# A change to a kernel

A Trainium2 kernel in raw Bass. Each change is traced through the code before it is run; then its result is given, and at the end why.

## The inputs

From the reference program:

~~~python
kernel_name = 'mk_gnn_preln_d2_gnn_r8_3ab9ff'
~~~

The reference program's inputs, by name, type and shape:

~~~text
x: float32 [12500, 64]
src: int32 [400000]
dst: int32 [400000]
edge_attr_64: float32 [400000, 64]
edge_weight: float32 [400000]
L0_gnn_W: float32 [64, 64]
L0_gnn_b: float32 [64]
L1_gnn_global_attr: float32 [512, 64]
L1_gnn_W1: float32 [192, 64]
L1_gnn_b1: float32 [64]
L1_gnn_W2: float32 [64, 64]
L1_gnn_b2: float32 [64]
L1_gnn_W3: float32 [64, 64]
L1_gnn_b3: float32 [64]
L1_gnn_g1: float32 [64]
L1_gnn_bt1: float32 [64]
L1_gnn_g2: float32 [64]
L1_gnn_bt2: float32 [64]
L1_gnn_g3: float32 [64]
L1_gnn_bt3: float32 [64]
~~~

## The kernel

This version passes the check below. Parts that the changes do not touch are left out, as marked.

~~~python
import concourse.bass as bass
from concourse import mybir
from contextlib import ExitStack
N = 12500
E = 400000
D = 64
P = 128
B = -(-N // P)
LAST = N - (B - 1) * P
NPAD = B * P
T = 25
CH = P * T
C = E // CH
G = 5
GT = T // G
K = GT
R = NPAD + P
NG = 7
GB = B // NG
GC = GB * D
GP = GB // 2
COLS = B // 2 * P
BAD = P - LAST
HALF = GC // 2
EPS = 1e-5
assert C * CH == E and C % 2 == 1 and B % (2 * NG) == 0 and T % K == 0
def gnn_kernel(nc, x, src, dst, ea, ew, w0, b0, gattr, w1, b1, w2, b2, w3, b3, g1, bt1, g2, bt2, g3, bt3, out):
    f32, bf16, i32 = mybir.dt.float32, mybir.dt.bfloat16, mybir.dt.int32
    ALU, ACT, AX = mybir.AluOpType, mybir.ActivationFunctionType, mybir.AxisListType
    ds = bass.ds
    src_v = src.rearrange("(c t) -> c t", t=T)
    dst_v = dst.rearrange("(c t) -> c t", t=T)
    ew_v = ew.rearrange("(c t) -> c t", t=T)
    ea_v = ea.rearrange("(c t) d -> c (t d)", t=T)
    dst_chunks = dst.rearrange("(c e) -> c e", e=CH)
    h_tab = nc.dram_tensor("h_tab", [P, B * D], f32).ap()
    h_rows = h_tab.rearrange("p (b d) -> (p b) d", d=D)
    sum_tab = nc.dram_tensor("sum_tab", [K * R, D], f32).ap()
    span_d = nc.dram_tensor("span_d", [C, 4], i32).ap()
    base_d = nc.dram_tensor("base_d", [C, 1], f32).ap()
    ctx = ExitStack()
    with ctx:
        def sb(name, shape, dt=f32):
            return ctx.enter_context(nc.sbuf_tensor(name, shape, dt))
        def sem(name):
            return ctx.enter_context(nc.semaphore(name))
        X = sb("X", [P, B * D])
        acc = sb("acc", [P, (B + 1) * D])
        Rl = sb("Rl", [P, COLS])
        rows_sb = sb("rows_sb", [P, 6 * T * D])
        by_parity = rows_sb[:, :].rearrange("p (k q n) -> p k q n", k=3, q=2)
        ea_s = by_parity[:, 0]
# ... lines 53 to 55 left out
        hrow = Rl[:, 0:2 * GC].rearrange("p (q n) -> p q n", q=2)
        src_i = sb("src_i", [P, 2, T], i32)
        dst_i = sb("dst_i", [P, 2, T], i32)
        ew_s = sb("ew_s", [P, 2, T])
# ... lines 60 to 86 left out
        pid_f = sb("pid_f", [P, 1])
        pmod_i = sb("pmod_i", [P, 1], i32)
        pmod_f = sb("pmod_f", [P, 1])
        kmod = sb("kmod", [P, 1])
        spare_row = sb("spare_row", [P, 1])
        ident = sb("ident", [P, P])
        ident_b = sb("ident_b", [P, P], bf16)
        fold = sb("fold", [P, P])
        before = sb("before", [P, P])
        sel_i = Rl[0:2 * T, 0:T * P].bitcast(i32)
        sel = sb("sel", [2 * T, T * P], bf16)
        pw_i = sb("pw_i", [P, 1], i32)
        pw_b = sb("pw_b", [P, 1], i32)
        pw_h = sb("pw_h", [P, 1], bf16)
        pw_f = pw_b[:, :].bitcast(f32)
        thr = sb("thr", [P, 1])
        dst_all = rows_sb[0:C, 0:CH].bitcast(i32)
        mm_i = sb("mm_i", [P, 2], i32)
        mm_f = sb("mm_f", [P, 1])
        mm_s = sb("mm_s", [P, 2], i32)
        span_f = sb("span_f", [P, 4])
        span_i = sb("span_i", [P, 4], i32)
        base_f = sb("base_f", [P, 1])
        spans = sb("spans", [1, C * 4], i32)
        bases = sb("bases", [P, C])
        Wd = sb("Wd", [P, 5, P])
        w1c = sb("w1c", [D, P])
        gcol = sb("gcol", [D, 1])
        brow = sb("brow", [P, D])
        vecs = sb("vecs", [P, 9])
        Ws = sb("Ws", [P, P])
        hg = sb("hg", [P, 2, GC])
        xc = sb("xc", [P, 2, GC])
        sq = sb("sq", [P, 2, GC])
        tsum = sb("tsum", [P, GC])
        ve = sb("ve", [P, GC])
        hT = sb("hT", [P, 2, GC])
        ln_s = sb("ln_s", [P, GB])
        ln_m = sb("ln_m", [P, GB])
        ln_v = sb("ln_v", [P, 2, GB])
        ln_r = sb("ln_r", [P, 2, GB])
        ln_q = sb("ln_q", [P, GB])
        eps_t = sb("eps_t", [P, 1])
        rc = sb("rc", [P, B])
        st = sb("st", [P, 16])
        bias = sb("bias", [P, 3])
        PS = ctx.enter_context(nc.psum_tensor("PS", [P, 8 * 512], f32))
        def bank(n, width, parts_n=P):
            return PS[0:parts_n, n * 512:n * 512 + width]
# ... lines 136 to 142 left out
        T_all = PS[:, 0:GC]
        V_ps = [PS[:, 1024 + j * 128:1024 + (j + 1) * 128] for j in range(GP)]
        V_all = PS[:, 1024:1024 + GC]
        Z_ps = [bank(4, HALF), bank(5, HALF)]
        small_ps = bank(6, 8)
        s_in = sem("inputs_loaded")
        s_w = sem("weights_loaded")
        s_da = sem("dst_loaded")
        s_zero = sem("zeros_ready")
        s_tabz = sem("tables_zeroed")
        s_iota = sem("iotas_ready")
        s_const = sem("constants_ready")
        s_sp = sem("spans_in_sbuf")
        s_spo = sem("spans_stored")
        s_spl = sem("spans_loaded")
        s_nw = sem("window_counts_ready")
        s_cum = sem("windows_summed")
        s_xc = sem("centred")
        s_sq = sem("squared")
        s_var = sem("variance_ready")
        s_std = sem("deviation_ready")
        s_h = sem("h_ready")
        s_hTp = sem("h_transposed")
        s_hTs = sem("h_transposed_in_sbuf")
        s_Hp = sem("h_table_product")
        s_Hs = sem("h_table_rows_in_sbuf")
        s_Ho = [sem("h_table_stored_even"), sem("h_table_stored_odd")]
        s_ldA = [sem("edges_loaded_even"), sem("edges_loaded_odd")]
        s_ldB = [sem("dst_weights_loaded_even"), sem("dst_weights_loaded_odd")]
# ... lines 172 to 186 left out
        s_sidx = sem("scatter_rows_ready")
        s_pace = sem("pool_passed_a_wait")
        s_free = sem("scatter_slots_free")
        s_g = [sem("gathered_even"), sem("gathered_odd")]
        s_tab = [sem(f"table_{k}_added") for k in range(K)]
# ... lines 192 to 211 left out
        s_wr = sem("next_weights_ready")
        s_b1 = sem("first_bias_ready")
        s_y = sem("normed_ready")
        s_yT = sem("normed_transposed")
        s_o = sem("out_rows_ready")
        s_out = [sem("out_stored_even"), sem("out_stored_odd")]
        block = ctx.enter_context(nc.Block())
        @block.sync
        def _(sp):
            sp.dma_start(dst_all, dst_chunks).then_inc(s_da, 16)
            sp.wait_ge(s_zero, 1)
            sp.dma_start(X[:, 0:(B - 1) * D].rearrange("p (b d) -> p b d", d=D),
                         x[0:(B - 1) * P, :].rearrange("(b p) d -> p b d", p=P)).then_inc(s_in, 16)
            sp.dma_start(X[0:LAST, (B - 1) * D:B * D], x[(B - 1) * P:N, :]).then_inc(s_in, 16)
            for n, w in enumerate((w0, w1[0:D, :], w1[D:2 * D, :], w2, w3)):
                for o in (0, D):
                    sp.dma_start(Wd[o:o + D, n, o:o + D], w).then_inc(s_w, 16)
            with nc.allow_non_contiguous_dma(reason="columns of 64 values"):
                for n, v in enumerate((b1, b2, b3, g1, g2, g3, bt1, bt2, bt3)):
                    for o in (0, D):
                        sp.dma_start(vecs[o:o + D, n:n + 1], v.rearrange("(d o) -> d o", o=1)).then_inc(s_w, 16)
                sp.dma_start(gcol[:, :], gattr[0:1, :].rearrange("o d -> d o")).then_inc(s_w, 16)
            for o in (0, D):
                sp.dma_start(w1c[:, o:o + D], w1[2 * D:3 * D, :]).then_inc(s_w, 16)
            sp.dma_start(brow[:, :], b0.rearrange("(o d) -> o d", o=1).broadcast_to([P, D])).then_inc(s_w, 16)
            def load_edges(c, q):
                rows = ds(c * P, P)
                sp.dma_start(src_i[:, q, :], src_v[rows, :]).then_inc(s_ldA[q], 16)
                sp.dma_start(ea_s[:, q, :], ea_v[rows, :]).then_inc(s_ldA[q], 16)
            def load_dst(c, q):
                rows = ds(c * P, P)
                sp.dma_start(dst_i[:, q, :], dst_v[rows, :]).then_inc(s_ldB[q], 16)
                sp.dma_start(ew_s[:, q, :], ew_v[rows, :]).then_inc(s_ldB[q], 16)
            sp.wait_ge(s_nw, 1)
            load_edges(0, 0)
            load_dst(0, 0)
            load_edges(1, 1)
            sp.wait_ge(s_sp, 1)
            sp.dma_start(span_d, span_i[0:C, :]).then_inc(s_spo, 16)
            sp.dma_start(base_d, base_f[0:C, :]).then_inc(s_spo, 16)
            sp.wait_ge(s_spo, 32)
            sp.dma_start(spans[:, :], span_d.rearrange("(o c) f -> o (c f)", o=1)).then_inc(s_spl, 16)
            with nc.allow_non_contiguous_dma(reason="one row for all partitions"):
                sp.dma_start(bases[:, :], base_d.rearrange("(o c) f -> o (c f)", o=1).broadcast_to([P, C])).then_inc(s_spl, 16)
            for i in range(NG):
                sp.wait_ge(s_Hs, i + 2)
                sp.dma_start(h_tab[:, i * GC:(i + 1) * GC], hrow[:, i % 2, :]).then_inc(s_Ho[i % 2], 16)
            def load_next(c, q):
                sp.wait_ge(s_sidx, c - 1)
                load_edges(c, q)
                sp.wait_ge(s_win, c)
                load_dst(c - 1, 1 - q)
            with sp.Fori(0, (C - 3) // 2) as i:
                load_next(2 * i + 2, 0)
                load_next(2 * i + 3, 1)
            load_next(C - 1, 0)
            sp.wait_ge(s_win, C)
            load_dst(C - 1, 0)
            for k in range(K):
                sp.wait_ge(s_tab[k], 16 * G * C)
            tabs = sum_tab.rearrange("(k r) d -> k (r d)", k=K)[:, 0:NPAD * D].rearrange("k (p b d) -> p k (b d)", p=P, b=B)
            def load_tables(i, q):
                for k in range(K):
                    sp.dma_start(tg[:, q, k, :], tabs[:, k, ds(i * GC, GC)]).then_inc(s_tg[q], 16)
            sp.wait_ge(s_win, C + 2)
            load_tables(0, 0)
# ... lines 278 to 286 left out
            for i in range(NG):
                sp.wait_ge(s_o, i + 1)
                rows = tg[:, i % 2, 0, :].rearrange("p (b d) -> p b d", d=D)
                nb = GB if i < NG - 1 else GB - 1
                sp.dma_start(o_v[:, i * GB:i * GB + nb, :], rows[:, 0:nb, :]).then_inc(s_out[i % 2], 16)
            sp.dma_start(out[(B - 1) * P:N, :], tg[0:LAST, (NG - 1) % 2, 0, GC - D:GC]).then_inc(s_out[(NG - 1) % 2], 16)
            sp.wait_ge(s_out[0], 16 * 5)
            sp.wait_ge(s_out[1], 16 * 3)
        @block.gpsimd
        def _(pool):
            nc.gpsimd.iota(iota_i[:, :], pattern=[[1, P]], base=0, channel_multiplier=0)
            nc.gpsimd.iota(pid_i[:, :], pattern=[[0, 1]], base=0, channel_multiplier=1)
            nc.gpsimd.iota(pw_i[:, :], pattern=[[0, 1]], base=190, channel_multiplier=-1)
            nc.gpsimd.iota(sel_i, pattern=[[1, T], [0, P]], base=0, channel_multiplier=0).then_inc(s_iota, 1)
            pool.wait_ge(s_zero, 1)
            for k in range(K):
                pool.dma_start(sum_tab[k * R:(k + 1) * R, :].rearrange("(p b) d -> p (b d)", p=P),
                               acc[:, :]).then_inc(s_tabz, 16)
            pool.wait_ge(s_tabz, 16 * K)
            def scatter(c, q, first=False):
                pool.wait_ge(s_sidx, c + 1)
                pool.wait_ge(s_Us, G * (c + 1) + 2)
                for t in range(T):
                    k, g = t % K, t // K
                    if not (first and g == 0):
                        pool.wait_ge(s_tab[k], 16 * (G * c + g))
                        pool.sem_inc(s_pace, 1)
                    pool.indirect_dma_start(
                        out=sum_tab, out_offset=bass.IndirectOffsetOnAxis(ap=sidx[:, q, t:t + 1], axis=0),
                        in_=ust[:, q, t * D:(t + 1) * D], in_offset=None,
                        element_offset=k * R * D, compute_op=ALU.add).then_inc(s_tab[k], 16)
                    if t == K - 1 and not first:
                        pool.sem_inc(s_free, 1)
            def gather(c, q):
                pool.wait_ge(s_gidx, c + 1)
                pool.wait_ge(s_win, c + 1)
                pool.sem_inc(s_pace, 1)
                for t in range(T):
                    pool.indirect_dma_start(
                        out=gat[:, q, t * D:(t + 1) * D], out_offset=None, in_=h_rows,
                        in_offset=bass.IndirectOffsetOnAxis(ap=gidx[:, q, t:t + 1], axis=0)).then_inc(s_g[q], 16)
            scatter(0, 0, first=True)
            pool.wait_ge(s_Ho[0], 16 * 4)
            pool.wait_ge(s_Ho[1], 16 * 3)
            gather(0, 0)
            with pool.Fori(0, (C - 1) // 2) as i:
                gather(2 * i + 1, 1)
                scatter(2 * i + 1, 1)
                gather(2 * i + 2, 0)
                scatter(2 * i + 2, 0)
        @block.scalar
        def _(act):
            act.wait_ge(s_const, 1)
            def square(n, q):
                act.wait_ge(s_xc, n + 1)
                nc.scalar.activation(sq[:, q, :], xc[:, q, :], ACT.Square).then_inc(s_sq, 1)
            def deviation(n, q):
                act.wait_ge(s_var, n + 1)
                nc.scalar.activation(ln_r[:, q, :], ln_v[:, q, :], ACT.Sqrt, bias=eps_t[:, :], scale=1.0 / D).then_inc(s_std, 1)
            def transposed_h(n):
                act.wait_ge(s_hTp, n + 1)
                nc.scalar.copy(hT[:, 0, :], T_all).then_inc(s_hTs, 1)
            def table_step(i, q):
                square(i + 1, 1 - q)
                deviation(i, q)
                transposed_h(i)
            square(0, 0)
            with act.Fori(0, (NG - 1) // 2) as i:
                table_step(2 * i, 0)
                table_step(2 * i + 1, 1)
            deviation(NG - 1, 0)
            transposed_h(NG - 1)
            def round_messages(c, q):
                for k in range(3):
                    act.wait_ge(s_md, 3 * c + k + 1)
                    nc.scalar.copy(msg_p[:, :, k, :], gat[:, q, :].rearrange("p (t d) -> p t d", d=D)).then_inc(s_mr, 1)
            def stage(c, q, loads):
                act.wait_ge(s_ldA[q], loads)
                for k in range(3):
                    if k:
                        act.wait_ge(s_ed, 2 * c + k)
                    nc.scalar.copy(ea_p[:, k, :], ea_s[:, q, :]).then_inc(s_er, 1)
                act.wait_ge(s_free, c + 1)
                for g in range(G):
                    b = (q + g) % 2
                    act.wait_ge(s_U, G * c + g + 3)
                    nc.scalar.copy(ust[:, q, g * GT * D:(g + 1) * GT * D], u_ps[b])
                    nc.scalar.copy(pw_s[:, g * GT:(g + 1) * GT], pw_ps[b]).then_inc(s_Us, 1)
            stage(0, 0, 32)
            stage(1, 1, 32)
            with act.Fori(0, (C - 3) // 2) as i:
                round_messages(2 * i, 0)
                stage(2 * i + 2, 0, 32 * i + 64)
                round_messages(2 * i + 1, 1)
                stage(2 * i + 3, 1, 32 * i + 64)
            round_messages(C - 3, 0)
            stage(C - 1, 0, 32 * ((C + 1) // 2))
            round_messages(C - 2, 1)
            round_messages(C - 1, 0)
            act.wait_ge(s_b1, 1)
            def first_layer(i):
                transposed_h(i + NG)
                act.wait_ge(s_vTp, i + 2)
                nc.scalar.copy(hT[:, 1, :], V_all).then_inc(s_vTs, 1)
                for h in range(2):
                    act.wait_ge(s_z, 2 * i + h + 1)
                    nc.scalar.activation(Rl[:, ds(i * GC + h * HALF, HALF)], Z_ps[h], ACT.Relu,
                                         bias=bias[:, 0:1]).then_inc(s_r, 1)
            square(NG, 0)
            with act.Fori(0, (NG - 1) // 2) as i:
# ... lines 397 to 402 left out
            for n in range(3):
                if n:
                    act.wait_ge(s_wr, n)
                    with act.Fori(0, NG) as i:
                        for h in range(2):
                            act.wait_ge(s_z, 2 * NG * n + 2 * i + h + 1)
                            nc.scalar.activation(Rl[:, ds(i * GC + h * HALF, HALF)], Z_ps[h], ACT.Relu,
                                                 bias=bias[:, n:n + 1]).then_inc(s_r, 1)
                act.wait_ge(s_mean, n + 1)
                nc.scalar.activation(acc[:, 0:COLS - BAD], Rl[:, 0:COLS - BAD], ACT.Square, bias=st[:, 2:3],
                                     accum_out=st[:, 3:4])
                nc.scalar.activation(acc[0:D, COLS - BAD:COLS], Rl[0:D, COLS - BAD:COLS], ACT.Square,
                                     bias=st[0:D, 2:3], accum_out=st[0:D, 4:5]).then_inc(s_dev, 1)
                act.wait_ge(s_vs, n + 1)
                nc.scalar.activation(st[:, 7:8], st[:, 6:7], ACT.Sqrt, bias=eps_t[:, :], scale=1.0 / N).then_inc(s_sd, 1)
        @block.vector
        def _(dve):
            V = nc.vector
            def fence():
                V.drain()
            def by_block(a):
                return a.rearrange("p (b d) -> p b d", d=D)
# ... lines 425 to 430 left out
            V.memset(eps_t[:, :], EPS)
            V.drain().then_inc(s_zero, 1)
            dve.wait_ge(s_iota, 1)
            V.tensor_copy(iota_f[:, :], iota_i[:, :])
# ... lines 435 to 453 left out
            V.tensor_scalar(sel[:, :], sel_i, kmod[0:2 * T, :], None, ALU.is_equal)
            V.drain().then_inc(s_const, 1)
            V.drain().then_inc(s_U, 2)
            V.drain().then_inc(s_Us, 2)
            V.drain().then_inc(s_M, 2)
            V.drain().then_inc(s_cm, 2)
            V.drain().then_inc(s_cu, 1)
            V.drain().then_inc(s_free, 2)
            V.drain().then_inc(s_Sm, G)
            V.drain().then_inc(s_acc, 1)
            V.drain().then_inc(s_win, 2)
            V.drain().then_inc(s_Hs, 1)
            V.drain().then_inc(s_vTp, 1)
            dve.wait_ge(s_da, 16)
            V.tensor_reduce(mm_i[0:C, 0:1], dst_all, AX.X, ALU.min)
            V.tensor_reduce(mm_i[0:C, 1:2], dst_all, AX.X, ALU.max)
            fence()
            V.tensor_single_scalar(mm_s[0:C, :], mm_i[0:C, :], 7, ALU.arith_shift_right)
            V.memset(span_f[0:C, 3:4], 0.0)
            fence()
            V.tensor_copy(span_f[0:C, 0:1], mm_s[0:C, 0:1])
            V.tensor_copy(mm_f[0:C, :], mm_s[0:C, 1:2])
            fence()
            V.scalar_tensor_tensor(out=span_f[0:C, 1:2], in0=mm_f[0:C, :], scalar=1.0, in1=span_f[0:C, 0:1],
                                   op0=ALU.add, op1=ALU.subtract)
            V.tensor_scalar(base_f[0:C, :], span_f[0:C, 0:1], float(P), None, ALU.mult)
            V.drain().then_inc(s_nw, 1)
            dve.wait_ge(s_w, 16 * 32)
            dve.wait_ge(s_cum, 1)
            V.tensor_copy(span_f[0:C, 2:3], small_ps[0:C, 0:1])
            V.tensor_tensor(bias[:, 0:1], small_ps[:, 1:2], vecs[:, 0:1], ALU.add).then_inc(s_b1, 1)
            fence()
            V.tensor_copy(span_i[0:C, :], span_f[0:C, :]).then_inc(s_sp, 1)
            def centre(i, q, second=False):
                xg = X[:, ds(i * GC, GC)]
                if second:
                    V.tensor_tensor(xg, xg, acc[:, ds(i * GC, GC)], ALU.add)
                    fence()
                V.tensor_reduce(ln_s[:, :], by_block(xg), AX.X, ALU.add)
                fence()
                V.tensor_scalar(ln_m[:, :], ln_s[:, :], 1.0 / D, None, ALU.mult)
                fence()
                V.tensor_tensor(by_block(xc[:, q, :]), by_block(xg), ln_m[:, :].unsqueeze(2).broadcast_to([P, GB, D]),
                                ALU.subtract).then_inc(s_xc, 1)
            def normalise(n, q):
                dve.wait_ge(s_sq, n + 1)
                V.tensor_reduce(ln_v[:, q, :], by_block(sq[:, q, :]), AX.X, ALU.add).then_inc(s_var, 1)
                dve.wait_ge(s_std, n + 1)
                V.reciprocal(ln_q[:, :], ln_r[:, q, :])
                fence()
                V.scalar_tensor_tensor(out=by_block(hg[:, q, :]), in0=by_block(xc[:, q, :]), scalar=0.0,
                                       in1=ln_q[:, :].unsqueeze(2).broadcast_to([P, GB, D]),
                                       op0=ALU.max, op1=ALU.mult).then_inc(s_h, 1)
            def table_rows(i):
                dve.wait_ge(s_Hp, i + 1)
                if i >= 2:
                    dve.wait_ge(s_Ho[i % 2], 16 * (i // 2))
                V.tensor_tensor(by_block(hrow[:, i % 2, :]), by_block(V_all),
                                brow[:, :].unsqueeze(1).broadcast_to([P, GB, D]), ALU.add).then_inc(s_Hs, 1)
            dve.wait_ge(s_in, 32)
            centre(0, 0)
            for i in range(NG):
                if i + 1 < NG:
                    centre(i + 1, (i + 1) % 2)
                normalise(i, i % 2)
                if i:
                    table_rows(i - 1)
            table_rows(NG - 1)
            def prepare(c, q, loads):
                dve.wait_ge(s_ldA[q], loads)
                V.tensor_single_scalar(hi_i[:, :], src_i[:, q, :], 7, ALU.arith_shift_right)
                V.tensor_single_scalar(lo_i[:, :], src_i[:, q, :], P - 1, ALU.bitwise_and)
                fence()
                V.tensor_copy(hi_f[:, :], hi_i[:, :])
                V.tensor_copy(lo_f[:, :], lo_i[:, :])
                fence()
                V.tensor_scalar(parts[:, 0:T], hi_f[:, :], float(P), None, ALU.mult)
                V.tensor_copy(parts[:, T:2 * T], lo_f[:, :])
                V.scalar_tensor_tensor(out=src_f[:, :], in0=hi_f[:, :], scalar=float(P), in1=lo_f[:, :],
                                       op0=ALU.mult, op1=ALU.add)
                V.scalar_tensor_tensor(out=row_f[:, :], in0=lo_f[:, :], scalar=float(B), in1=hi_f[:, :],
                                       op0=ALU.mult, op1=ALU.add)
                V.drain().then_inc(s_parts, 1)
                V.tensor_copy(gidx[:, q, :], row_f[:, :]).then_inc(s_gidx, 1)
                for k in range(2):
                    dve.wait_ge(s_er, 3 * c + k + 1)
                    V.tensor_tensor(ea_s[:, q, :], ea_s[:, q, :], ea_p[:, k, :], ALU.subtract).then_inc(s_ed, 1)
                dve.wait_ge(s_pT, c + 1)
                V.tensor_copy(partsT[:, :], ptT_ps[0:2 * T, :]).then_inc(s_pTs, 1)
                for g in range(G):
                    b = (q + g) % 2
                    n = G * c + g
                    dve.wait_ge(s_cm, n + 1)
                    tiles = slice(g * GT, (g + 1) * GT)
                    V.tensor_tensor(oh_lo[:, b, :].rearrange("p (t i) -> p t i", i=P),
                                    iota_b[:, :].unsqueeze(1).broadcast_to([P, GT, P]),
                                    lo_f[:, tiles].unsqueeze(2).broadcast_to([P, GT, P]), ALU.is_equal)
                    V.tensor_tensor(oh_hi[:, b, :].rearrange("p (t i) -> p t i", i=B),
                                    iota_b[:, 0:B].unsqueeze(1).broadcast_to([P, GT, B]),
                                    hi_f[:, tiles].unsqueeze(2).broadcast_to([P, GT, B]), ALU.is_equal).then_inc(s_oh, 1)
                    dve.wait_ge(s_bc, n + 1)
                    dve.wait_ge(s_U, n + 1)
                    V.tensor_tensor(Mt[:, b, :].rearrange("p (t i) -> p t i", i=P),
                                    bc_ps[b].rearrange("p (t i) -> p t i", i=P),
                                    src_f[:, g * GT:(g + 1) * GT].unsqueeze(2).broadcast_to([P, GT, P]),
                                    ALU.is_equal).then_inc(s_M, 1)
                dve.wait_ge(s_cm, G * (c + 1) + 2)
                V.tensor_tensor(cnt[:, :], cnt[:, :], cnt_ps, ALU.add).then_inc(s_cu, 1)
                dve.wait_ge(s_Us, G * (c + 1) + 2)
                V.tensor_scalar(flag[:, :], pw_s[:, :], thr[:, :], None, ALU.is_lt)
                V.tensor_scalar(row_f[:, :], row_f[:, :], spare_row[:, :], None, ALU.subtract)
                fence()
                V.tensor_tensor(row_f[:, :], row_f[:, :], flag[:, :], ALU.mult)
                fence()
                dve.wait_ge(s_free, c + 1)
                V.tensor_scalar(sidx[:, q, :], row_f[:, :], spare_row[:, :], None, ALU.add).then_inc(s_sidx, 1)
            def windows(c, q, pairs):
                dve.wait_ge(s_ldB[q], 32 * pairs)
                dve.wait_ge(s_g[q], 16 * T * pairs)
                rows = gat[:, q, :].rearrange("p (t d) -> p t d", d=D)
                V.tensor_tensor(rows, rows, ew_s[:, q, :].unsqueeze(2).broadcast_to([P, T, D]), ALU.mult).then_inc(s_md, 1)
                V.tensor_copy(drel[:, :], dst_i[:, q, :])
                fence()
                V.tensor_scalar(drel[:, :], drel[:, :], bases[:, ds(c, 1)], None, ALU.subtract)
                fence()
                for k in range(2):
                    dve.wait_ge(s_mr, 3 * c + k + 1)
                    V.tensor_tensor(rows, rows, msg_p[:, :, k, :], ALU.subtract).then_inc(s_md, 1)
                first = dve.value_load(spans[0:1, ds(4 * c, 1)], min_val=0, max_val=B - 1)
                count = dve.value_load(spans[0:1, ds(4 * c + 1, 1)], min_val=1, max_val=B)
                done = dve.value_load(spans[0:1, ds(4 * c + 2, 1)], min_val=0, max_val=B * C)
                with dve.Fori(0, count) as j:
                    for g in range(G):
                        dve.wait_ge(s_Sm, (done + j) * G + g + 1)
                        V.tensor_tensor(St[:, g, :].rearrange("p (t i) -> p t i", i=P),
                                        iota_b[:, :].unsqueeze(1).broadcast_to([P, GT, P]),
                                        drel[:, g * GT:(g + 1) * GT].unsqueeze(2).broadcast_to([P, GT, P]),
                                        ALU.is_equal).then_inc(s_S, 1)
                    dve.wait_ge(s_Sm, (done + j) * G + 2 * G)
                    V.tensor_scalar(drel[:, :], drel[:, :], float(P), None, ALU.subtract)
                    a = acc[:, ds(nc.s_assert_within(first + j, min_val=0, max_val=B - 1) * D, D)]
                    V.tensor_reduce(wsum[:, :], win_ps.rearrange("p (k d) -> p d k", k=3), AX.X, ALU.add).then_inc(s_acc, 1)
                    fence()
                    V.tensor_tensor(a, a, wsum[:, :], ALU.add)
                    fence()
                V.drain().then_inc(s_win, 1)
            dve.wait_ge(s_spl, 32)
            prepare(0, 0, 32)
            prepare(1, 1, 32)
            with dve.Fori(0, (C - 3) // 2) as i:
                windows(2 * i, 0, i + 1)
                prepare(2 * i + 2, 0, 32 * i + 64)
                windows(2 * i + 1, 1, i + 1)
                prepare(2 * i + 3, 1, 32 * i + 64)
            windows(C - 3, 0, (C - 1) // 2)
            prepare(C - 1, 0, 32 * ((C + 1) // 2))
# ... lines 610 to 614 left out
            def mean_edges(i, q, loads):
                dve.wait_ge(s_tg[q], 16 * K * loads)
                V.tensor_tensor(tsum[:, :], tg[:, q, 0, :], tg[:, q, 1, :], ALU.add)
                for k in range(2, K):
                    fence()
                    V.tensor_tensor(tsum[:, :], tsum[:, :], tg[:, q, k, :], ALU.add)
                fence()
                dve.wait_ge(s_vTp, i + 1)
                V.tensor_tensor(by_block(ve[:, :]), by_block(tsum[:, :]),
                                rc[:, ds(i * GB, GB)].unsqueeze(2).broadcast_to([P, GB, D]), ALU.mult).then_inc(s_v, 1)
            fence()
            centre(0, 0, second=True)
            with dve.Fori(0, (NG - 1) // 2) as i:
                for q in range(2):
                    n = 2 * i + q
                    centre(n + 1, 1 - q, second=True)
                    dve.wait_ge(s_hTp, NG + n - 1)
                    normalise(NG + n, q)
                    mean_edges(n, q, i + 1)
            normalise(2 * NG - 1, 0)
            mean_edges(NG - 1, 0, (NG + 1) // 2)
            for n in range(3):
                dve.wait_ge(s_r, 2 * NG * (n + 1))
                V.memset(Rl[D:P, COLS - BAD:COLS], 0.0)
                fence()
                V.tensor_reduce(st[:, 0:1], Rl[:, :], AX.X, ALU.add).then_inc(s_sum, 1)
                dve.wait_ge(s_tot, n + 1)
                V.tensor_scalar(st[:, 1:2], small_ps[:, 2:3], 1.0 / N, None, ALU.mult)
                V.tensor_scalar(st[:, 2:3], small_ps[:, 2:3], -1.0 / N, None, ALU.mult).then_inc(s_mean, 1)
                dve.wait_ge(s_dev, n + 1)
                V.tensor_tensor(st[:, 5:6], st[:, 3:4], st[:, 4:5], ALU.add).then_inc(s_vp, 1)
                dve.wait_ge(s_vt, n + 1)
                V.tensor_copy(st[:, 6:7], small_ps[:, 3:4]).then_inc(s_vs, 1)
                dve.wait_ge(s_sd, n + 1)
                V.reciprocal(st[:, 8:9], st[:, 7:8])
# ... lines 650 to 653 left out
                fence()
                V.tensor_tensor(st[:, 11:12], vecs[:, 6 + n:7 + n], st[:, 10:11], ALU.subtract).then_inc(s_bn, 1)
                if n < 2:
                    V.tensor_scalar(Ws[:, :], Wd[:, 3 + n, :], st[:, 9:10], None, ALU.mult)
                    dve.wait_ge(s_bp, n + 1)
                    V.tensor_tensor(bias[:, n + 1:n + 2], small_ps[:, 4:5], vecs[:, n + 1:n + 2], ALU.add).then_inc(s_wr, 1)
            fence()
            for i in range(NG):
                V.tensor_scalar(hg[:, i % 2, :], Rl[:, i * GC:(i + 1) * GC], st[:, 9:10], st[:, 11:12],
                                ALU.mult, ALU.add).then_inc(s_y, 1)
                dve.wait_ge(s_yT, i + 1)
                if i >= 2:
                    dve.wait_ge(s_out[i % 2], 16 * (i // 2))
                V.tensor_tensor(tg[:, i % 2, 0, :], X[:, i * GC:(i + 1) * GC], T_all, ALU.add).then_inc(s_o, 1)
        @block.tensor
        def _(pe):
            mm = nc.tensor.matmul
            pe.wait_ge(s_const, 1)
            pe.wait_ge(s_nw, 1)
            pe.wait_ge(s_w, 16 * 32)
            mm(small_ps[0:C, 0:1], before[0:C, 0:C], span_f[0:C, 1:2], start=True, stop=True)
            mm(small_ps[:, 1:2], w1c[:, :], gcol[:, :], start=True, stop=True).then_inc(s_cum, 1)
            def transpose_h(q):
                for j in range(GP):
                    last = nc.tensor.transpose(T_ps[j], hg[:, q, j * P:(j + 1) * P], ident[:, :])
                return last
            def table_product(i, q):
                pe.wait_ge(s_h, i + 1)
                transpose_h(q).then_inc(s_hTp, 1)
                pe.wait_ge(s_hTs, i + 1)
                pe.wait_ge(s_Hs, i + 1)
                for j in range(GP):
                    last = mm(V_ps[j], hT[:, 0, j * P:(j + 1) * P], Wd[:, 0, :], start=True, stop=True)
                last.then_inc(s_Hp, 1)
            with pe.Fori(0, (NG - 1) // 2) as i:
                table_product(2 * i, 0)
                table_product(2 * i + 1, 1)
            table_product(NG - 1, 0)
            def broadcast(c, q, g):
                b = (q + g) % 2
                pe.wait_ge(s_M, G * c + g + 1)
                for j in range(GT):
                    t = g * GT + j
                    last = mm(bc_ps[b][:, j * P:(j + 1) * P], sel[:, t * P:(t + 1) * P], partsT[:, :], start=True, stop=True)
                last.then_inc(s_bc, 1)
            def prepare(c, q):
                pe.wait_ge(s_parts, c + 1)
                pe.wait_ge(s_cu, c + 1)
                nc.tensor.transpose(ptT_ps, parts[:, :], ident_b[:, :]).then_inc(s_pT, 1)
                pe.wait_ge(s_pTs, c + 1)
                broadcast(c, q, 0)
                broadcast(c, q, 1)
                for g in range(G):
                    b = (q + g) % 2
                    n = G * c + g
                    pe.wait_ge(s_M, n + 3)
                    pe.wait_ge(s_Us, n + 1)
                    if g == 0:
                        pe.wait_ge(s_er, 3 * c + 3)
                    for j in range(GT):
                        t = g * GT + j
                        mask = Mt[:, b, j * P:(j + 1) * P]
                        for k in range(3):
                            mm(u_ps[b][:, j * D:(j + 1) * D], mask, ea_p[:, k, t * D:(t + 1) * D], start=(k == 0), stop=(k == 2))
                        last = mm(pw_ps[b][:, j:j + 1], mask, pw_h[:, :], start=True, stop=True)
                    last.then_inc(s_U, 1)
                    pe.wait_ge(s_oh, n + 1)
                    for j in range(GT):
                        t = g * GT + j
                        last = mm(cnt_ps, oh_lo[:, b, j * P:(j + 1) * P], oh_hi[:, b, j * B:(j + 1) * B],
                                  start=(t == 0), stop=(t == T - 1))
                    last.then_inc(s_cm, 1)
                    if g + 2 < G:
                        broadcast(c, q, g + 2)
            def windows(c, q):
                pe.wait_ge(s_mr, 3 * c + 3)
                count = pe.value_load(spans[0:1, ds(4 * c + 1, 1)], min_val=1, max_val=B)
                done = pe.value_load(spans[0:1, ds(4 * c + 2, 1)], min_val=0, max_val=B * C)
                with pe.Fori(0, count) as j:
                    pe.wait_ge(s_acc, done + j + 1)
                    for g in range(G):
                        pe.wait_ge(s_S, (done + j) * G + g + 1)
                        for t in range(GT):
                            e = g * GT + t
                            last = mm(win_ps, St[:, g, t * P:(t + 1) * P], msg_p[:, e, :, :],
                                      start=(e == 0), stop=(e == T - 1))
                        last.then_inc(s_Sm, 1)
            pe.wait_ge(s_spl, 32)
            prepare(0, 0)
            prepare(1, 1)
            with pe.Fori(0, (C - 3) // 2) as i:
                windows(2 * i, 0)
                prepare(2 * i + 2, 0)
                windows(2 * i + 1, 1)
                prepare(2 * i + 3, 1)
            windows(C - 3, 0)
            prepare(C - 1, 0)
            windows(C - 2, 1)
            windows(C - 1, 0)
            def first_layer(i, q):
                pe.wait_ge(s_h, NG + i + 1)
                transpose_h(q).then_inc(s_hTp, 1)
                pe.wait_ge(s_v, i + 1)
                for j in range(GP):
                    last = nc.tensor.transpose(V_ps[j], ve[:, j * P:(j + 1) * P], ident[:, :])
                last.then_inc(s_vTp, 1)
                pe.wait_ge(s_hTs, NG + i + 1)
                pe.wait_ge(s_vTs, i + 1)
                for h in range(2):
                    cols = slice(h * HALF, (h + 1) * HALF)
                    mm(Z_ps[h], Wd[:, 1, :], hT[:, 0, cols], start=True, stop=False)
                    mm(Z_ps[h], Wd[:, 2, :], hT[:, 1, cols], start=False, stop=True).then_inc(s_z, 1)
            with pe.Fori(0, (NG - 1) // 2) as i:
                first_layer(2 * i, 0)
                first_layer(2 * i + 1, 1)
            first_layer(NG - 1, 0)
            for n in range(3):
                if n:
                    pe.wait_ge(s_wr, n)
                    with pe.Fori(0, NG) as i:
                        for h in range(2):
                            pe.wait_ge(s_r, 2 * NG * n + 2 * i + h - 1)
                            mm(Z_ps[h], Ws[:, :], Rl[:, ds(i * GC + h * HALF, HALF)], start=True, stop=True).then_inc(s_z, 1)
                pe.wait_ge(s_sum, n + 1)
                mm(small_ps[:, 2:3], fold[:, :], st[:, 0:1], start=True, stop=True).then_inc(s_tot, 1)
                pe.wait_ge(s_vp, n + 1)
                mm(small_ps[:, 3:4], fold[:, :], st[:, 5:6], start=True, stop=True).then_inc(s_vt, 1)
                if n < 2:
                    pe.wait_ge(s_bn, n + 1)
                    mm(small_ps[:, 4:5], Wd[:, 3 + n, :], st[:, 11:12], start=True, stop=True).then_inc(s_bp, 1)
            for i in range(NG):
                pe.wait_ge(s_y, i + 1)
                transpose_h(i % 2).then_inc(s_yT, 1)
_INS = ["x", "src", "dst", "edge_attr_64", "edge_weight", "L0_gnn_W", "L0_gnn_b", "L1_gnn_global_attr",
        "L1_gnn_W1", "L1_gnn_b1", "L1_gnn_W2", "L1_gnn_b2", "L1_gnn_W3", "L1_gnn_b3",
        "L1_gnn_g1", "L1_gnn_bt1", "L1_gnn_g2", "L1_gnn_bt2", "L1_gnn_g3", "L1_gnn_bt3"]
def kernel(**inputs):
# ... lines 791 to 795 left out
    for name in _INS:
        a = np.ascontiguousarray(inputs[name])
        arrays[f"in_{name}"] = a
        args.append(nc.dram_tensor(f"in_{name}", a.shape, mybir.dt.from_np(a.dtype), kind="ExternalInput").ap())
    out = nc.dram_tensor("out_0", (N, D), mybir.dt.float32, kind="ExternalOutput").ap()
# ... lines 801 to 804 left out
~~~

## The check

Each version is built for the chip and then run in the instruction-level simulator with its race detector on. The run must end, and the outputs must be finite and agree with the reference within bounds. A version can fail by a data race, a semaphore race, a deadlock, NaN or inf, wrong values, a read of memory that it has not written, or a refusal by the build. The simulator fills memory that was never written with NaN and refuses most reads of bytes that still belong to an earlier tile. The race detector takes semaphore waits and drains, with what follows from them, as order. Queue order serves between TensorE's matmuls and transposes, except in the row-tile case below; on another engine it does not order a compute instruction's write after an earlier compute instruction's read, whatever the distance. It also counts as data races, when nothing orders them, two engines on one PSUM bank and 32-partition quadrant, reads included; two matmuls from different row tiles of one tiling mode into one bank and quadrant; and two Pool instructions in which different Q7 cores both read or both write the same 16 partitions, the cores being counted from each operand's start partition. A wait on an engine's compute instruction covers its earlier compute instructions. Most reads of SBUF or PSUM bytes last written under another tensor's name are refused, padding included.

## Change 1, to the kernel above

~~~diff
--- before.py
+++ after.py
@@ -93,14 +93,14 @@
         ident_b = sb("ident_b", [P, P], bf16)
         fold = sb("fold", [P, P])
         before = sb("before", [P, P])
-        sel_i = Rl[0:2 * T, 0:T * P].bitcast(i32)
+        sel_i = rows_sb[0:2 * T, 4 * T * D:4 * T * D + T * P].bitcast(i32)
         sel = sb("sel", [2 * T, T * P], bf16)
         pw_i = sb("pw_i", [P, 1], i32)
         pw_b = sb("pw_b", [P, 1], i32)
         pw_h = sb("pw_h", [P, 1], bf16)
         pw_f = pw_b[:, :].bitcast(f32)
         thr = sb("thr", [P, 1])
-        dst_all = rows_sb[0:C, 0:CH].bitcast(i32)
+        dst_all = rows_sb[0:C, 2 * T * D:2 * T * D + CH].bitcast(i32)
         mm_i = sb("mm_i", [P, 2], i32)
         mm_f = sb("mm_f", [P, 1])
         mm_s = sb("mm_s", [P, 2], i32)
@@ -149,7 +149,6 @@
         s_w = sem("weights_loaded")
         s_da = sem("dst_loaded")
         s_zero = sem("zeros_ready")
-        s_tabz = sem("tables_zeroed")
         s_iota = sem("iotas_ready")
         s_const = sem("constants_ready")
         s_sp = sem("spans_in_sbuf")
@@ -218,7 +217,16 @@
         block = ctx.enter_context(nc.Block())
         @block.sync
         def _(sp):
-            sp.dma_start(dst_all, dst_chunks).then_inc(s_da, 16)
+            def load_edges(c, q):
+                rows = ds(c * P, P)
+                sp.dma_start(src_i[:, q, :], src_v[rows, :]).then_inc(s_ldA[q], 16)
+                sp.dma_start(ea_s[:, q, :], ea_v[rows, :]).then_inc(s_ldA[q], 16)
+            def load_dst(c, q):
+                rows = ds(c * P, P)
+                sp.dma_start(dst_i[:, q, :], dst_v[rows, :]).then_inc(s_ldB[q], 16)
+                sp.dma_start(ew_s[:, q, :], ew_v[rows, :]).then_inc(s_ldB[q], 16)
+            load_edges(0, 0)
+            load_edges(1, 1)
             sp.wait_ge(s_zero, 1)
             sp.dma_start(X[:, 0:(B - 1) * D].rearrange("p (b d) -> p b d", d=D),
                          x[0:(B - 1) * P, :].rearrange("(b p) d -> p b d", p=P)).then_inc(s_in, 16)
@@ -234,18 +242,11 @@
             for o in (0, D):
                 sp.dma_start(w1c[:, o:o + D], w1[2 * D:3 * D, :]).then_inc(s_w, 16)
             sp.dma_start(brow[:, :], b0.rearrange("(o d) -> o d", o=1).broadcast_to([P, D])).then_inc(s_w, 16)
-            def load_edges(c, q):
-                rows = ds(c * P, P)
-                sp.dma_start(src_i[:, q, :], src_v[rows, :]).then_inc(s_ldA[q], 16)
-                sp.dma_start(ea_s[:, q, :], ea_v[rows, :]).then_inc(s_ldA[q], 16)
-            def load_dst(c, q):
-                rows = ds(c * P, P)
-                sp.dma_start(dst_i[:, q, :], dst_v[rows, :]).then_inc(s_ldB[q], 16)
-                sp.dma_start(ew_s[:, q, :], ew_v[rows, :]).then_inc(s_ldB[q], 16)
-            sp.wait_ge(s_nw, 1)
-            load_edges(0, 0)
+            sp.dma_start(dst_all, dst_chunks).then_inc(s_da, 16)
             load_dst(0, 0)
-            load_edges(1, 1)
+            for i in range(NG):
+                sp.wait_ge(s_Hs, i + 2)
+                sp.dma_start(h_tab[:, i * GC:(i + 1) * GC], hrow[:, i % 2, :]).then_inc(s_Ho[i % 2], 16)
             sp.wait_ge(s_sp, 1)
             sp.dma_start(span_d, span_i[0:C, :]).then_inc(s_spo, 16)
             sp.dma_start(base_d, base_f[0:C, :]).then_inc(s_spo, 16)
@@ -253,9 +254,6 @@
             sp.dma_start(spans[:, :], span_d.rearrange("(o c) f -> o (c f)", o=1)).then_inc(s_spl, 16)
             with nc.allow_non_contiguous_dma(reason="one row for all partitions"):
                 sp.dma_start(bases[:, :], base_d.rearrange("(o c) f -> o (c f)", o=1).broadcast_to([P, C])).then_inc(s_spl, 16)
-            for i in range(NG):
-                sp.wait_ge(s_Hs, i + 2)
-                sp.dma_start(h_tab[:, i * GC:(i + 1) * GC], hrow[:, i % 2, :]).then_inc(s_Ho[i % 2], 16)
             def load_next(c, q):
                 sp.wait_ge(s_sidx, c - 1)
                 load_edges(c, q)
@@ -268,7 +266,7 @@
             sp.wait_ge(s_win, C)
             load_dst(C - 1, 0)
             for k in range(K):
-                sp.wait_ge(s_tab[k], 16 * G * C)
+                sp.wait_ge(s_tab[k], 16 * G * C + 16)
             tabs = sum_tab.rearrange("(k r) d -> k (r d)", k=K)[:, 0:NPAD * D].rearrange("k (p b d) -> p k (b d)", p=P, b=B)
             def load_tables(i, q):
                 for k in range(K):
@@ -301,16 +299,14 @@
             pool.wait_ge(s_zero, 1)
             for k in range(K):
                 pool.dma_start(sum_tab[k * R:(k + 1) * R, :].rearrange("(p b) d -> p (b d)", p=P),
-                               acc[:, :]).then_inc(s_tabz, 16)
-            pool.wait_ge(s_tabz, 16 * K)
+                               acc[:, :]).then_inc(s_tab[k], 16)
             def scatter(c, q, first=False):
                 pool.wait_ge(s_sidx, c + 1)
                 pool.wait_ge(s_Us, G * (c + 1) + 2)
                 for t in range(T):
                     k, g = t % K, t // K
-                    if not (first and g == 0):
-                        pool.wait_ge(s_tab[k], 16 * (G * c + g))
-                        pool.sem_inc(s_pace, 1)
+                    pool.wait_ge(s_tab[k], 16 * (G * c + g) + 16)
+                    pool.sem_inc(s_pace, 1)
                     pool.indirect_dma_start(
                         out=sum_tab, out_offset=bass.IndirectOffsetOnAxis(ap=sidx[:, q, t:t + 1], axis=0),
                         in_=ust[:, q, t * D:(t + 1) * D], in_offset=None,
@@ -326,36 +322,22 @@
                         out=gat[:, q, t * D:(t + 1) * D], out_offset=None, in_=h_rows,
                         in_offset=bass.IndirectOffsetOnAxis(ap=gidx[:, q, t:t + 1], axis=0)).then_inc(s_g[q], 16)
             scatter(0, 0, first=True)
+            scatter(1, 1)
+            pool.wait_ge(s_nw, 1)
             pool.wait_ge(s_Ho[0], 16 * 4)
             pool.wait_ge(s_Ho[1], 16 * 3)
             gather(0, 0)
-            with pool.Fori(0, (C - 1) // 2) as i:
-                gather(2 * i + 1, 1)
-                scatter(2 * i + 1, 1)
+            gather(1, 1)
+            with pool.Fori(0, (C - 3) // 2) as i:
                 gather(2 * i + 2, 0)
                 scatter(2 * i + 2, 0)
+                gather(2 * i + 3, 1)
+                scatter(2 * i + 3, 1)
+            gather(C - 1, 0)
+            scatter(C - 1, 0)
         @block.scalar
         def _(act):
             act.wait_ge(s_const, 1)
-            def square(n, q):
-                act.wait_ge(s_xc, n + 1)
-                nc.scalar.activation(sq[:, q, :], xc[:, q, :], ACT.Square).then_inc(s_sq, 1)
-            def deviation(n, q):
-                act.wait_ge(s_var, n + 1)
-                nc.scalar.activation(ln_r[:, q, :], ln_v[:, q, :], ACT.Sqrt, bias=eps_t[:, :], scale=1.0 / D).then_inc(s_std, 1)
-            def transposed_h(n):
-                act.wait_ge(s_hTp, n + 1)
-                nc.scalar.copy(hT[:, 0, :], T_all).then_inc(s_hTs, 1)
-            def table_step(i, q):
-                square(i + 1, 1 - q)
-                deviation(i, q)
-                transposed_h(i)
-            square(0, 0)
-            with act.Fori(0, (NG - 1) // 2) as i:
-                table_step(2 * i, 0)
-                table_step(2 * i + 1, 1)
-            deviation(NG - 1, 0)
-            transposed_h(NG - 1)
             def round_messages(c, q):
                 for k in range(3):
                     act.wait_ge(s_md, 3 * c + k + 1)
@@ -372,8 +354,27 @@
                     act.wait_ge(s_U, G * c + g + 3)
                     nc.scalar.copy(ust[:, q, g * GT * D:(g + 1) * GT * D], u_ps[b])
                     nc.scalar.copy(pw_s[:, g * GT:(g + 1) * GT], pw_ps[b]).then_inc(s_Us, 1)
+            def square(n, q):
+                act.wait_ge(s_xc, n + 1)
+                nc.scalar.activation(sq[:, q, :], xc[:, q, :], ACT.Square).then_inc(s_sq, 1)
+            def deviation(n, q):
+                act.wait_ge(s_var, n + 1)
+                nc.scalar.activation(ln_r[:, q, :], ln_v[:, q, :], ACT.Sqrt, bias=eps_t[:, :], scale=1.0 / D).then_inc(s_std, 1)
+            def transposed_h(n):
+                act.wait_ge(s_hTp, n + 1)
+                nc.scalar.copy(hT[:, 0, :], T_all).then_inc(s_hTs, 1)
+            def table_step(i, q):
+                square(i + 1, 1 - q)
+                deviation(i, q)
+                transposed_h(i)
             stage(0, 0, 32)
             stage(1, 1, 32)
+            square(0, 0)
+            with act.Fori(0, (NG - 1) // 2) as i:
+                table_step(2 * i, 0)
+                table_step(2 * i + 1, 1)
+            deviation(NG - 1, 0)
+            transposed_h(NG - 1)
             with act.Fori(0, (C - 3) // 2) as i:
                 round_messages(2 * i, 0)
                 stage(2 * i + 2, 0, 32 * i + 64)
@@ -464,26 +465,6 @@
             V.drain().then_inc(s_win, 2)
             V.drain().then_inc(s_Hs, 1)
             V.drain().then_inc(s_vTp, 1)
-            dve.wait_ge(s_da, 16)
-            V.tensor_reduce(mm_i[0:C, 0:1], dst_all, AX.X, ALU.min)
-            V.tensor_reduce(mm_i[0:C, 1:2], dst_all, AX.X, ALU.max)
-            fence()
-            V.tensor_single_scalar(mm_s[0:C, :], mm_i[0:C, :], 7, ALU.arith_shift_right)
-            V.memset(span_f[0:C, 3:4], 0.0)
-            fence()
-            V.tensor_copy(span_f[0:C, 0:1], mm_s[0:C, 0:1])
-            V.tensor_copy(mm_f[0:C, :], mm_s[0:C, 1:2])
-            fence()
-            V.scalar_tensor_tensor(out=span_f[0:C, 1:2], in0=mm_f[0:C, :], scalar=1.0, in1=span_f[0:C, 0:1],
-                                   op0=ALU.add, op1=ALU.subtract)
-            V.tensor_scalar(base_f[0:C, :], span_f[0:C, 0:1], float(P), None, ALU.mult)
-            V.drain().then_inc(s_nw, 1)
-            dve.wait_ge(s_w, 16 * 32)
-            dve.wait_ge(s_cum, 1)
-            V.tensor_copy(span_f[0:C, 2:3], small_ps[0:C, 0:1])
-            V.tensor_tensor(bias[:, 0:1], small_ps[:, 1:2], vecs[:, 0:1], ALU.add).then_inc(s_b1, 1)
-            fence()
-            V.tensor_copy(span_i[0:C, :], span_f[0:C, :]).then_inc(s_sp, 1)
             def centre(i, q, second=False):
                 xg = X[:, ds(i * GC, GC)]
                 if second:
@@ -510,15 +491,6 @@
                     dve.wait_ge(s_Ho[i % 2], 16 * (i // 2))
                 V.tensor_tensor(by_block(hrow[:, i % 2, :]), by_block(V_all),
                                 brow[:, :].unsqueeze(1).broadcast_to([P, GB, D]), ALU.add).then_inc(s_Hs, 1)
-            dve.wait_ge(s_in, 32)
-            centre(0, 0)
-            for i in range(NG):
-                if i + 1 < NG:
-                    centre(i + 1, (i + 1) % 2)
-                normalise(i, i % 2)
-                if i:
-                    table_rows(i - 1)
-            table_rows(NG - 1)
             def prepare(c, q, loads):
                 dve.wait_ge(s_ldA[q], loads)
                 V.tensor_single_scalar(hi_i[:, :], src_i[:, q, :], 7, ALU.arith_shift_right)
@@ -597,9 +569,38 @@
                     V.tensor_tensor(a, a, wsum[:, :], ALU.add)
                     fence()
                 V.drain().then_inc(s_win, 1)
-            dve.wait_ge(s_spl, 32)
             prepare(0, 0, 32)
             prepare(1, 1, 32)
+            dve.wait_ge(s_da, 16)
+            V.tensor_reduce(mm_i[0:C, 0:1], dst_all, AX.X, ALU.min)
+            V.tensor_reduce(mm_i[0:C, 1:2], dst_all, AX.X, ALU.max)
+            fence()
+            V.tensor_single_scalar(mm_s[0:C, :], mm_i[0:C, :], 7, ALU.arith_shift_right)
+            V.memset(span_f[0:C, 3:4], 0.0)
+            fence()
+            V.tensor_copy(span_f[0:C, 0:1], mm_s[0:C, 0:1])
+            V.tensor_copy(mm_f[0:C, :], mm_s[0:C, 1:2])
+            fence()
+            V.scalar_tensor_tensor(out=span_f[0:C, 1:2], in0=mm_f[0:C, :], scalar=1.0, in1=span_f[0:C, 0:1],
+                                   op0=ALU.add, op1=ALU.subtract)
+            V.tensor_scalar(base_f[0:C, :], span_f[0:C, 0:1], float(P), None, ALU.mult)
+            V.drain().then_inc(s_nw, 1)
+            dve.wait_ge(s_in, 32)
+            centre(0, 0)
+            for i in range(NG):
+                if i + 1 < NG:
+                    centre(i + 1, (i + 1) % 2)
+                normalise(i, i % 2)
+                if i:
+                    table_rows(i - 1)
+            table_rows(NG - 1)
+            dve.wait_ge(s_w, 16 * 32)
+            dve.wait_ge(s_cum, 1)
+            V.tensor_copy(span_f[0:C, 2:3], small_ps[0:C, 0:1])
+            V.tensor_tensor(bias[:, 0:1], small_ps[:, 1:2], vecs[:, 0:1], ALU.add).then_inc(s_b1, 1)
+            fence()
+            V.tensor_copy(span_i[0:C, :], span_f[0:C, :]).then_inc(s_sp, 1)
+            dve.wait_ge(s_spl, 32)
             with dve.Fori(0, (C - 3) // 2) as i:
                 windows(2 * i, 0, i + 1)
                 prepare(2 * i + 2, 0, 32 * i + 64)
@@ -669,10 +670,6 @@
         def _(pe):
             mm = nc.tensor.matmul
             pe.wait_ge(s_const, 1)
-            pe.wait_ge(s_nw, 1)
-            pe.wait_ge(s_w, 16 * 32)
-            mm(small_ps[0:C, 0:1], before[0:C, 0:C], span_f[0:C, 1:2], start=True, stop=True)
-            mm(small_ps[:, 1:2], w1c[:, :], gcol[:, :], start=True, stop=True).then_inc(s_cum, 1)
             def transpose_h(q):
                 for j in range(GP):
                     last = nc.tensor.transpose(T_ps[j], hg[:, q, j * P:(j + 1) * P], ident[:, :])
@@ -685,10 +682,6 @@
                 for j in range(GP):
                     last = mm(V_ps[j], hT[:, 0, j * P:(j + 1) * P], Wd[:, 0, :], start=True, stop=True)
                 last.then_inc(s_Hp, 1)
-            with pe.Fori(0, (NG - 1) // 2) as i:
-                table_product(2 * i, 0)
-                table_product(2 * i + 1, 1)
-            table_product(NG - 1, 0)
             def broadcast(c, q, g):
                 b = (q + g) % 2
                 pe.wait_ge(s_M, G * c + g + 1)
@@ -738,9 +731,17 @@
                             last = mm(win_ps, St[:, g, t * P:(t + 1) * P], msg_p[:, e, :, :],
                                       start=(e == 0), stop=(e == T - 1))
                         last.then_inc(s_Sm, 1)
-            pe.wait_ge(s_spl, 32)
             prepare(0, 0)
             prepare(1, 1)
+            pe.wait_ge(s_w, 16 * 32)
+            with pe.Fori(0, (NG - 1) // 2) as i:
+                table_product(2 * i, 0)
+                table_product(2 * i + 1, 1)
+            table_product(NG - 1, 0)
+            pe.wait_ge(s_nw, 1)
+            mm(small_ps[0:C, 0:1], before[0:C, 0:C], span_f[0:C, 1:2], start=True, stop=True)
+            mm(small_ps[:, 1:2], w1c[:, :], gcol[:, :], start=True, stop=True).then_inc(s_cum, 1)
+            pe.wait_ge(s_spl, 32)
             with pe.Fori(0, (C - 3) // 2) as i:
                 windows(2 * i, 0)
                 prepare(2 * i + 2, 0)
~~~

### Trace

1. Hunks in order.
- `sel_i` moves from `Rl` to `rows_sb` columns 6400:9600, and `dst_all` from columns 0:3200 to 3200:6400.
- `s_tabz` is removed.
- sync: `load_edges(0,0)` and `(1,1)` go first, `dst_all` goes after the weights, and the h-table stores go before the span stores.
- `s_tab[k]` final wait gains 16.
- gpsimd: the zeroing DMAs increment `s_tab[k]`. Every scatter add waits with +16. Order is now scatter 0, scatter 1, wait `s_nw`, gather 0, gather 1, then pairs.
- scalar, vector, tensor: `stage`/`prepare` 0 and 1 move before the table phase. The span computation splits around it, and the `small_ps` products follow it.

2. Numbers: B=98, C=125, G=5, GT=K=5, T·D=1600, CH=3200, GC=896. `rows_sb` has 9600 columns and `by_parity` is (k, q, n), so `ea_s` is 0:3200. The lines naming the other two thirds are left out; the new `pool.wait_ge(s_nw, 1)` before `gather` fits `gat` at 3200:6400 and `ust` at 6400:9600.

3. Does either moved view collide? `ea_s` is loaded at once and touches neither view. The `sel_i` iota is waited for through `s_iota`. DVE reads it, then drains into `s_const`. ACT waits `s_const` before `stage` writes `ust`. `dst_all` is written by DMA, reduced after `s_da`, then drained into `s_nw`, and Pool waits for that before gathering. Both views carry the name `rows_sb`, so no foreign-name read arises, and both slices end inside 9600. Pool's iota still starts at partition 0.

4. Can the early edge loads, now ahead of `s_zero`, meet a DVE memset? The memsets are partly left out. What shows is that `dst_all` already landed on `rows_sb` 0:3200 before `s_zero`, so a memset there would have raced earlier. For `src_i` nothing printed clears it.

5. `s_tab[k]`: the zeroing gives 16. Chunk 0, g=0 waits 16, g=1 waits 32; chunk 1, g=0 waits 16·5+16=96, which is one zeroing plus five adds. The last add (c=124, g=4) waits 16·624+16=10000, and sync waits 16·625+16=10016. One DMA per semaphore is in flight at a time, so no wait can be met by a mixture. A DMA needs its full 16, as the Trainium skill's DMA page says, and each wait is for full counts.

6. With `s_tabz` gone, scatter t=0 may run while tables 1 to 4 are still being zeroed. `element_offset=k * R * D` keeps table k in its own R rows, and adds to different tables already overlapped before. The other purpose of `s_tabz` was guarding `acc`, read by the zeroing DMAs and later written by `windows`. `scatter(0)` waits on all five `s_tab[k]`, then `gather(0)` raises `s_g[0]`, and `windows(0)` waits for it. That chain still orders them.

7. Is there a Pool cycle? `scatter(1)` needs `s_sidx` 2 and `s_Us` 12, supplied by `prepare(1)` and `stage(1)`; these need `s_free` 2, given initially. `scatter(1)` raises `s_free` to 3 after waiting for all chunk 0 adds, which is what `prepare(2)` and `stage(2)` want. `gather(1)` wants `s_gidx` 2 and `s_win` 2, the latter initial. Middle trip: `gather(2)` wants `s_gidx` 3 and `s_win` 3; `scatter(2)` wants `s_sidx` 3 and gives `s_free` 4 for `prepare(3)`; `gather(3)` wants `s_gidx` 4, raised early in `prepare(3)`, and `s_win` 4 from `windows(1)`, whose data came from `gather(1)`. The Fori has 61 trips, covering c=2..123, and the tail does 124. The waits are all served.

8. Are `gidx` and `sidx` reused safely? `prepare(2)` writes `gidx` q=0 after `windows(0)` waited 16·25 on `s_g[0]`. `prepare(3)` follows `windows(1)` likewise. `sidx` is written after `s_free`, as step 7 traced.

9. Sync against DVE: after `load_dst(0,0)`, sync waits `s_Hs` 2..8. DVE supplies them from `table_rows`, which from i=2 waits for `s_Ho`, whose stores sync issues in the same loop. DVE's new order is prepare 0, 1, dst reduction, tables, `s_w`, `s_cum`, `s_sp`, `s_spl`. PE's is prepare 0, 1, tables, small products, `s_spl`. ACT's is stage 0, 1, tables, loop. Sync reaches `s_sp` only after the h stores, and DVE needs no span before that. No cycle.

10. Removed guard: DVE once waited `s_w` 16·32 before `table_rows` reads `brow`; now that wait comes later. The count is 10+18+1+2+1=32. PE executes `pe.wait_ge(s_w, 16 * 32)` before `table_product`, which raises `s_Hp`, and `table_rows` waits `s_Hp` first. The order follows transitively, and `Wd` is covered directly.

11. PSUM: T_all uses banks 0 and 1, V_all banks 2 and 3, `small_ps` bank 6; the bank lines for prepare are left out. The first transpose waits `s_h` 1, which follows every DVE read in prepare 0 and 1. `normalise(0)` also waited `s_std` from ACT, placed after `stage(1)`, so ACT's `u_ps` and `pw_ps` reads precede it too. Whichever banks prepare uses, table writes come after their readers. The bank 6 products wait `s_nw`, after `prepare(1)` read `cnt_ps`, and no accumulation group is open then.

12. Return to prepare and windows: PE waits `s_spl`, which follows `s_sp`, which follows `table_rows(6)` and the `small_ps` reads. ACT's `T_all` reads are covered by `s_hTs`. So `prepare(2)` and `windows(0)` find the banks free.

13. Does an early prepare result get lost in the table phase? `gidx`, `sidx` and `ust` are used by Pool. The table phase writes `xc`, `sq`, `ln_*`, `hg`, `hT` and `hrow`, the printed ones being separate tensors except `hrow` in `Rl`. A hidden scratch in `Rl` cannot be ruled out, though temporary masks would be consumed before `s_Hp`. The sync stores of `hrow` complete before `gather(0)` through `s_Ho` 64 and 48.

14. `load_next(2,0)` waits `s_sidx` 1, after `prepare(0)` consumed `ea_s` and `src_i`; ACT's third `ea_p` copy is covered by PE's `s_er` wait, then `s_U`, `s_Us`. `s_ldA[0]` waiters have passed by then.

15. Weighing: no printed line leads to a fault. The riskiest new access is `table_rows` reading `brow` without its own `s_w` wait, closed by PE's `s_w` wait through `s_Hp`. Next is the `dst_all` overlay, closed by `s_nw`. The residue is the unseen aliases. The forecast is a pass.

Verdict before the run: it passes the check (chance of passing: 83 in 100).

### Result

The version passed the check.

## Why change 1 passed

A near version failed with a data race:

~~~text
RaceCondition: Single-core race (core 0)
WRITE(rows_sb) without proper synchronization with prior op READ(rows_sb) which is DVE instruction #140, but this WRITE is only synchronized with DVE instructions through #138. The current op is SDMA packets on SWDGE queue 0 (qPoolDynamic) engines 0,1,2,3,4,5,6,7,8,9,10,11,12,13,14,15 (#55 on engine 0).
Prior Instruction I-2083 : DVE TensorReduce out=[dt.int32@mm_i_set+1:[[2, 125], [1, 1]]] in=[dt.int32@rows_sb_set+3200:[[9600, 125], [1, 3200]]] op=AluOpType.max axis=AxisListType.X 
[cut]
~~~

From that version to this one:

~~~diff
--- before.py
+++ after.py
@@ -324,4 +324,5 @@
             scatter(0, 0, first=True)
             scatter(1, 1)
+            pool.wait_ge(s_nw, 1)
             pool.wait_ge(s_Ho[0], 16 * 4)
             pool.wait_ge(s_Ho[1], 16 * 3)
@@ -571,4 +572,18 @@
             prepare(0, 0, 32)
             prepare(1, 1, 32)
+            dve.wait_ge(s_da, 16)
+            V.tensor_reduce(mm_i[0:C, 0:1], dst_all, AX.X, ALU.min)
+            V.tensor_reduce(mm_i[0:C, 1:2], dst_all, AX.X, ALU.max)
+            fence()
+            V.tensor_single_scalar(mm_s[0:C, :], mm_i[0:C, :], 7, ALU.arith_shift_right)
+            V.memset(span_f[0:C, 3:4], 0.0)
+            fence()
+            V.tensor_copy(span_f[0:C, 0:1], mm_s[0:C, 0:1])
+            V.tensor_copy(mm_f[0:C, :], mm_s[0:C, 1:2])
+            fence()
+            V.scalar_tensor_tensor(out=span_f[0:C, 1:2], in0=mm_f[0:C, :], scalar=1.0, in1=span_f[0:C, 0:1],
+                                   op0=ALU.add, op1=ALU.subtract)
+            V.tensor_scalar(base_f[0:C, :], span_f[0:C, 0:1], float(P), None, ALU.mult)
+            V.drain().then_inc(s_nw, 1)
             dve.wait_ge(s_in, 32)
             centre(0, 0)
@@ -580,18 +595,4 @@
                     table_rows(i - 1)
             table_rows(NG - 1)
-            dve.wait_ge(s_da, 16)
-            V.tensor_reduce(mm_i[0:C, 0:1], dst_all, AX.X, ALU.min)
-            V.tensor_reduce(mm_i[0:C, 1:2], dst_all, AX.X, ALU.max)
-            fence()
-            V.tensor_single_scalar(mm_s[0:C, :], mm_i[0:C, :], 7, ALU.arith_shift_right)
-            V.memset(span_f[0:C, 3:4], 0.0)
-            fence()
-            V.tensor_copy(span_f[0:C, 0:1], mm_s[0:C, 0:1])
-            V.tensor_copy(mm_f[0:C, :], mm_s[0:C, 1:2])
-            fence()
-            V.scalar_tensor_tensor(out=span_f[0:C, 1:2], in0=mm_f[0:C, :], scalar=1.0, in1=span_f[0:C, 0:1],
-                                   op0=ALU.add, op1=ALU.subtract)
-            V.tensor_scalar(base_f[0:C, :], span_f[0:C, 0:1], float(P), None, ALU.mult)
-            V.drain().then_inc(s_nw, 1)
             dve.wait_ge(s_w, 16 * 32)
             dve.wait_ge(s_cum, 1)
~~~

The weak spot is the `rows_sb` overlay. `dst_all` now covers columns 3200:6400, while the gathers write another view, likely the same third (the lines defining `gat` are left out). The rule comes from the check and the message: a DMA write must be ordered by waits after the DVE read of the same bytes.

Here both `tensor_reduce` instructions precede `V.drain().then_inc(s_nw, 1)`, and Pool executes `pool.wait_ge(s_nw, 1)` before `gather(0, 0)`.

In the near version that wait is absent and the reductions follow `table_rows(NG - 1)`. Pool's last guards were `s_Ho` and `gather`'s own waits. They reach DVE only through earlier work, likely #138, the last `table_rows` add. The message names DVE #140, the max `TensorReduce` reading `rows_sb_set+3200`, against an SWDGE write, likely a gather.

The passing version changes two things. By the code, the earlier reduction is also covered through `s_Hs`, the h stores and `s_Ho`, so either change alone would seem to order the pair; neither alone was run. In the kernel before the change, `dst_all` lay on 0:3200, the `ea_s` third, and sync's `sp.wait_ge(s_nw, 1)` guarded the edge loads.

On a chip. No chip run of this version is shown, and a pass in the simulator leaves that open.

The trace in hindsight. The forecast was right. Step 3 decided it: DVE drains into `s_nw` "and Pool waits for that before gathering", the order the near version lacked. Step 15 ranked this second, behind the `brow` read closed in step 10. The recount gives 96, 10000 and 10016 for the table waits, 61 trips, 32 weight loads, and `s_Ho` at 64 and 48.

Step 2's places for `gat` and `ust`, step 11's banks for `prepare` and step 13's scratch in `Rl` rest on left-out lines. The near message supports a Pool DMA write overlapping the `dst_all` third. The pass settles step 4's doubt about early `src_i` loads, and the hidden aliases, for the simulator only.

To carry over. When a setup buffer is moved onto another view of a shared tensor and its reader is reordered, check that the DMA writing that view waits on something raised after the last read, not merely on an earlier instruction of the same engine.
